# A change to a kernel

A Trainium2 kernel in raw Bass. Each change is traced through the code before it is run; then its result is given, and at the end why.

## The inputs

From the reference program:

~~~python
kernel_name = 'mk_dlrm_tower_d1_rec_r8_c673d0'
~~~

The reference program's inputs, by name, type and shape:

~~~text
dense_ctx: float32 [1024, 16]
ids: int32 [1024, 32]
tbl_0: float32 [1250, 64]
tbl_1: float32 [125000, 64]
tbl_2: float32 [1000, 64]
tbl_3: float32 [1000, 64]
tbl_4: float32 [1250, 64]
tbl_5: float32 [1000, 64]
tbl_6: float32 [1250, 64]
tbl_7: float32 [1000, 64]
tbl_8: float32 [1250, 64]
tbl_9: float32 [1250, 64]
tbl_10: float32 [1250, 64]
tbl_11: float32 [12500, 64]
tbl_12: float32 [125000, 64]
tbl_13: float32 [1250, 64]
tbl_14: float32 [1250, 64]
tbl_15: float32 [1000, 64]
tbl_16: float32 [12500, 64]
tbl_17: float32 [1250, 64]
tbl_18: float32 [1250, 64]
tbl_19: float32 [125000, 64]
tbl_20: float32 [1000, 64]
tbl_21: float32 [1250, 64]
tbl_22: float32 [1000, 64]
tbl_23: float32 [12500, 64]
tbl_24: float32 [1000, 64]
tbl_25: float32 [1000, 64]
tbl_26: float32 [1250, 64]
tbl_27: float32 [1250, 64]
tbl_28: float32 [12500, 64]
tbl_29: float32 [1000, 64]
tbl_30: float32 [1000, 64]
tbl_31: float32 [12500, 64]
W_top1: float32 [208, 512]
b_top1: float32 [512]
W_top2: float32 [512, 256]
b_top2: float32 [256]
W_top3: float32 [256, 1]
L0_rec_W0: float32 [128, 1024]
L0_rec_b0: float32 [128]
L0_rec_W1: float32 [128, 2048]
L0_rec_b1: float32 [128]
~~~

## The kernel

This version passes the check below.

~~~python
import numpy as np
import concourse.bass as bass
import concourse.mybir as mybir
from contextlib import ExitStack
def cin_tower_program(nc, ids, ident, select, w0_fwd, w0_rev, w0_far, w1, b0, b1, dense, wt1a, wt1b, bt1, wt2, bt2,
                      wt3, tables, y):
    fp32 = mybir.dt.float32
    fp32r = mybir.dt.float32r
    bf16 = mybir.dt.bfloat16
    ALU = mybir.AluOpType
    ACT = mybir.ActivationFunctionType
    AX = mybir.AxisListType
    P = 128
    Q = 32
    F = len(tables)
    D = tables[0].shape[1]
    B = y.shape[0]
    G = B // P
    ND = 4
    N = ND * P
    BPG = D // ND
    T = G * BPG
    NR = F // 4
    RT = NR + 1
    CHUNKS = [(0, 2), (2, 4), (4, 6), (6, 8), (8, 9)]
    NC = len(CHUNKS)
    Z0 = NR // 2
    Z1 = 2 * NR
    ZH = Z1 // 2
    WAY_MADE = [("split", 0), ("whole", 2), ("whole", 4), ("low", 0), ("whole", 6)]
    WAY_TAKEN = [2, 4, 6, 0]
    SPLIT = [k for kind, k in WAY_MADE if kind == "split"]
    NSH = len(SPLIT)
    NSP = 2 * NSH
    NH = ZH // 2 - NSH
    ZT = Z0 // 2 + 2 * NH
    NZ = 4
    NS = 2
    PARTS = 3
    PF = PARTS * F
    SPLITS = 4
    DS = D // SPLITS
    BPS = DS // ND
    HID = 64
    J1 = wt1a.shape[1] // P
    J2 = wt2.shape[2] // P
    GATHERED = 16 * F
    with ExitStack() as ctx:
        def sb(name, shape, dt=fp32):
            return ctx.enter_context(nc.sbuf_tensor(name, shape, dt))
        def sem(name):
            return ctx.enter_context(nc.semaphore(name))
        ids_sb = sb("ids_sb", [P, G * F], mybir.dt.int32)
        ident_sb = sb("ident_sb", [P, P], bf16)
        select_sb = sb("select_sb", [PF, RT, P], bf16)
        w0_sb = sb("w0_sb", [P, Z0, P])
        w0r_sb = sb("w0r_sb", [P, Z0, P])
        w0m_sb = sb("w0m_sb", [3 * Q, P])
        w0m_high = sb("w0m_high", [3 * Q, P], fp32r)
        w0m_stack = sb("w0m_stack", [3 * Q, P], fp32r)
        w1_sb = sb("w1_sb", [P, Z1, P])
        b0_sb = sb("b0_sb", [P, 1])
        b1_sb = sb("b1_sb", [P, 1])
        wt1a_sb = sb("wt1a_sb", [P, J1 * P])
        wt1b_sb = sb("wt1b_sb", [P, J1 * P])
        bt1_sb = sb("bt1_sb", [P, J1])
        wt2_sb = sb("wt2_sb", [P, J1, J2 * P])
        bt2_sb = sb("bt2_sb", [P, J2])
        wt3_sb = sb("wt3_sb", [P, J2])
        emb = sb("emb", [P, F, D])
        rest = sb("rest", [P, DS, F])
        parts = sb("parts", [P, 2, D, PF], bf16)
        stage = sb("stage", [P, 2, ND, PF], bf16)
        turned_x = sb("turned_x", [PF, 2, N], bf16)
        feat = sb("feat", [P, 2, RT, N])
        prod = sb("prod", [P, NZ, 2, N])
        full = sb("full", [P, NS, 2, N])
        high = sb("high", [P, NS, 2, N], fp32r)
        low = sb("low", [P, NS, 2, N], fp32r)
        far = sb("far", [Q, 2, N])
        far_stack = sb("far_stack", [3 * Q, 2, N], fp32r)
        w1_high = sb("w1_high", [P, NSP, 2, P], fp32r)
        w1_low = sb("w1_low", [P, NSP, 2, P], fp32r)
        hid = sb("hid", [P, 2, 2, N])
        rel0 = sb("rel0", [P, 2, N])
        rel1 = sb("rel1", [P, 2, N])
        acc0 = sb("acc0", [P, G * N])
        acc1 = sb("acc1", [P, G * N])
        emb_flat = emb[:, :, :].rearrange("p f d -> p (f d)")
        top_a = emb_flat[:, 0:B]
        top_b = emb_flat[:, B:2 * B]
        feat_flat = feat[:, :, :, :].rearrange("p a r n -> p (a r n)")
        h1 = feat_flat[:, 0:J1 * B].rearrange("p (j b) -> p j b", b=B)
        h2 = feat_flat[:, J1 * B:(J1 + J2) * B].rearrange("p (j b) -> p j b", b=B)
        y_sb = feat_flat[0:1, (J1 + J2) * B:(J1 + J2 + 1) * B]
        turn = [ctx.enter_context(nc.psum_tensor(f"turn{i}", [P, 2 * N], fp32)) for i in range(2)]
        turn_x = ctx.enter_context(nc.psum_tensor("turn_x", [P, N], fp32))
        out0 = ctx.enter_context(nc.psum_tensor("out0", [P, N], fp32))
        out1 = [ctx.enter_context(nc.psum_tensor(f"out1_{i}", [P, N], fp32)) for i in range(2)]
        banks = [turn[0][:, 0:N], turn[0][:, N:2 * N], turn[1][:, 0:N], turn[1][:, N:2 * N],
                 turn_x[:, :], out0[:, :], out1[0][:, :], out1[1][:, :]]
        ids_loaded = sem("ids_loaded")
        gathered = sem("gathered")
        split_step = sem("split_step")
        split = sem("split")
        ident_loaded = sem("ident_loaded")
        w0_loaded = sem("w0_loaded")
        w0_summed = sem("w0_summed")
        w0m_rounded = sem("w0m_rounded")
        w0m_split = sem("w0m_split")
        w1_loaded = sem("w1_loaded")
        bias_loaded = sem("bias_loaded")
        top_loaded = sem("top_loaded")
        acc_cleared = sem("acc_cleared")
        staged = sem("staged")
        x_turned = sem("x_turned")
        x_copied = sem("x_copied")
        selected = sem("selected")
        feat_ready = sem("feat_ready")
        prod_ready = sem("prod_ready")
        prod_used = sem("prod_used")
        full_ready = sem("full_ready")
        high_ready = sem("high_ready")
        low_ready = sem("low_ready")
        split_used = sem("split_used")
        far_ready = sem("far_ready")
        far_rounded = sem("far_rounded")
        far_split = sem("far_split")
        far_used = sem("far_used")
        w1_rounded = sem("w1_rounded")
        w1_split = sem("w1_split")
        hid_ready = sem("hid_ready")
        rel0_ready = sem("rel0_ready")
        rel1_ready = sem("rel1_ready")
        pooled0 = sem("pooled0")
        pooled1 = sem("pooled1")
        folded = sem("folded")
        top_sum = sem("top_sum")
        top_act = sem("top_act")
        stored = sem("stored")
        def wait(eng, semaphore, value):
            if not isinstance(value, int) or value > 0:
                eng.wait_ge(semaphore, value)
        def products_before(t):
            return Z0 // 2 + ZT * t
        def steps(eng, step):
            step(0, 0)
            step(1, 1)
            with eng.Fori(1, T // 2 - 2) as pair:
                step(pair * 2, 0)
                step(pair * 2 + 1, 1)
            for t in range(T - 4, T):
                step(t, t % 2)
        def is_last(t):
            return isinstance(t, int) and t == T - 1
        block = ctx.enter_context(nc.Block())
        @block.sync
        def _(sp):
            sp.dma_start(ids_sb[:, :], ids).then_inc(ids_loaded, 16)
            sp.dma_start(ident_sb[:, :], ident).then_inc(ident_loaded, 16)
            sp.dma_start(select_sb[:, :, :], select).then_inc(ident_loaded, 16)
            sp.dma_start(w0_sb[:, :, :], w0_fwd).then_inc(w0_loaded, 16)
            sp.dma_start(w0r_sb[:, :, :], w0_rev).then_inc(w0_loaded, 16)
            sp.dma_start(w0m_sb[:, :], w0_far).then_inc(w0_loaded, 16)
            sp.dma_start(b0_sb[:, :], b0).then_inc(bias_loaded, 16)
            sp.dma_start(b1_sb[:, :], b1).then_inc(bias_loaded, 16)
            sp.dma_start(w1_sb[:, :, :], w1).then_inc(w1_loaded, 16)
            sp.dma_start(wt1a_sb[:, :], wt1a).then_inc(top_loaded, 16)
            sp.dma_start(wt1b_sb[:, :], wt1b).then_inc(top_loaded, 16)
            sp.dma_start(bt1_sb[:, :], bt1).then_inc(top_loaded, 16)
            sp.dma_start(wt2_sb[:, :, :], wt2).then_inc(top_loaded, 16)
            sp.dma_start(bt2_sb[:, :], bt2).then_inc(top_loaded, 16)
            sp.dma_start(wt3_sb[:, :], wt3).then_inc(top_loaded, 16)
            sp.wait_ge(split, SPLITS * G)
            sp.dma_start(top_a[0:HID, :], dense).then_inc(top_loaded, 16)
            sp.wait_ge(top_act, 2 * J1 + 2 * J2 + 2)
            sp.dma_start(y.rearrange("b a -> a b"), y_sb).then_inc(stored, 16)
            sp.wait_ge(stored, 16)
        @block.gpsimd
        def _(pool):
            def gather(g):
                for f in range(F):
                    nc.gpsimd.indirect_dma_start(
                        emb[:, f, :], None, tables[f],
                        bass.IndirectOffsetOnAxis(ap=ids_sb[:, g * F + f:g * F + f + 1], axis=0))\
                        .then_inc(gathered, 16)
            def split_rows(g):
                pool.wait_ge(gathered, GATHERED * (g + 1))
                if g >= 2:
                    pool.wait_ge(staged, BPG * (g - 1))
                for h in range(SPLITS):
                    n = 3 * (g * SPLITS + h)
                    x = emb[:, :, h * DS:(h + 1) * DS].rearrange("p f d -> p d f")
                    p0, p1, p2 = (parts[:, g % 2, h * DS:(h + 1) * DS, F * i:F * i + F] for i in range(PARTS))
                    nc.gpsimd.tensor_copy(p0, x).then_inc(split_step, 1)
                    pool.wait_ge(split_step, n + 1)
                    if g + h > 0:
                        pool.wait_ge(split, g * SPLITS + h)
                    nc.gpsimd.tensor_tensor(rest[:, :, :], x, p0, op=ALU.subtract).then_inc(split_step, 1)
                    pool.wait_ge(split_step, n + 2)
                    nc.gpsimd.tensor_copy(p1, rest[:, :, :]).then_inc(split_step, 1)
                    pool.wait_ge(split_step, n + 3)
                    nc.gpsimd.tensor_tensor(p2, rest[:, :, :], p1, op=ALU.subtract).then_inc(split, 1)
            pool.wait_ge(ids_loaded, 16)
            for g in range(G):
                if g >= 1:
                    pool.wait_ge(split, SPLITS * g)
                gather(g)
                if g == 0:
                    nc.gpsimd.memset(acc0[:, :], 0.0).then_inc(acc_cleared, 1)
                    nc.gpsimd.memset(acc1[:, :], 0.0).then_inc(acc_cleared, 1)
                split_rows(g)
        @block.scalar
        def _(act):
            def stage_block(t, par):
                wait(act, split, t // BPS + 1)
                wait(act, x_turned, t - 1)
                src = bass.AP(parts, (t & (2 * BPG - 1)) * (ND * PF), [[2 * D * PF, P], [1, ND * PF]])
                nc.scalar.activation(stage[:, par, :, :].rearrange("p d s -> p (d s)"), src, ACT.Copy)\
                    .then_inc(staged, 1)
            def copy_x(t, par):
                wait(act, x_turned, t + 1)
                wait(act, selected, NC * (t - 1))
                nc.scalar.activation(turned_x[:, par, :], turn_x[0:PF, :], ACT.Copy).then_inc(x_copied, 1)
            def copy_chunk(t, par, c):
                lo, hi = CHUNKS[c]
                n = (NC * par + c) % 2
                wait(act, selected, NC * t + c + 1)
                nc.scalar.activation(feat[:, par, lo:hi, :],
                                     turn[n][:, 0:(hi - lo) * N].rearrange("p (r n) -> p r n", n=N),
                                     ACT.Copy).then_inc(feat_ready, 1)
            def round_pair(t, way, i):
                m = NSP * t + NSH * way + i
                at = (NSH * way + i) % NS
                wait(act, full_ready, m + 1)
                wait(act, split_used, m - NS + 1)
                nc.scalar.activation(high[:, at, :, :], full[:, at, :, :], ACT.Copy).then_inc(high_ready, 1)
            def round_far(t, par):
                wait(act, far_ready, t + 1)
                wait(act, far_used, t - 1)
                for q in (0, 2):
                    nc.scalar.activation(far_stack[Q * q:Q * q + Q, par, :], far[:, par, :], ACT.Copy)\
                        .then_inc(far_rounded, 1)
            def relu0(t, par):
                wait(act, far_used, t + 1)
                for q in (0, 2):
                    last = nc.scalar.activation(hid[Q * q:Q * q + HID, par, 0, :], out0[0:HID, :],
                                                ACT.Relu, bias=b0_sb[0:HID, :])
                last.then_inc(hid_ready, 1)
                for q in range(4):
                    h = (q + 1) % 2
                    last = nc.scalar.activation(hid[Q * q:Q * q + Q, par, 1, :], out0[Q * h:Q * h + Q, :],
                                                ACT.Relu, bias=b0_sb[Q * h:Q * h + Q, :])
                last.then_inc(hid_ready, 1)
                wait(act, pooled0, t - 1)
                nc.scalar.activation(rel0[HID:P, par, :], out0[HID:P, :], ACT.Relu,
                                     bias=b0_sb[HID:P, :]).then_inc(rel0_ready, 1)
            def relu1(t, par):
                wait(act, split_used, NSP * (t + 1))
                wait(act, pooled1, t - 1)
                nc.scalar.activation(rel1[:, par, :], out1[par][:, :], ACT.Relu,
                                     bias=b1_sb[:, :]).then_inc(rel1_ready, 1)
            stage_block(0, 0)
            stage_block(1, 1)
            copy_x(0, 0)
            copy_x(1, 1)
            for c in range(NC):
                copy_chunk(0, 0, c)
            stage_block(2, 0)
            act.wait_ge(w0_loaded, 48)
            nc.scalar.activation(w0m_high[:, :], w0m_sb[:, :], ACT.Copy).then_inc(w0m_rounded, 1)
            nc.scalar.activation(w0m_stack[0:2 * Q, :], w0m_sb[0:2 * Q, :], ACT.Copy).then_inc(w0m_rounded, 1)
            round_far(0, 0)
            act.wait_ge(w1_loaded, 16)
            for way in range(2):
                for i, k in enumerate(SPLIT):
                    k += way * ZH
                    nc.scalar.activation(w1_high[:, way * NSH + i, :, :], w1_sb[:, k:k + 2, :], ACT.Copy)\
                        .then_inc(w1_rounded, 1)
            act.wait_ge(bias_loaded, 32)
            relu0(0, 0)
            round_pair(0, 0, 0)
            def step(t, par):
                more = not is_last(t)
                if more:
                    wait(act, prod_ready, products_before(t))
                    copy_chunk(t + 1, 1 - par, 0)
                    copy_chunk(t + 1, 1 - par, 1)
                if more:
                    copy_chunk(t + 1, 1 - par, 2)
                if not (isinstance(t, int) and t == 0):
                    relu1(t - 1, 1 - par)
                if more:
                    copy_chunk(t + 1, 1 - par, 3)
                    round_far(t + 1, 1 - par)
                    copy_chunk(t + 1, 1 - par, 4)
                for i in range(NSH):
                    round_pair(t, 1, i)
                if more:
                    relu0(t + 1, 1 - par)
                if not (isinstance(t, int) and t >= T - 2):
                    copy_x(t + 2, par)
                if more:
                    round_pair(t + 1, 0, 0)
                if not (isinstance(t, int) and t >= T - 3):
                    stage_block(t + 3, 1 - par)
            steps(act, step)
            relu1(T - 1, 1)
            act.wait_ge(top_loaded, 16 * 7)
            for half in range(2):
                for j in range(J1):
                    act.wait_ge(top_sum, half * J1 + j + 1)
                    nc.scalar.activation(h1[:, j, half * N:half * N + N], banks[half * J1 + j], ACT.Relu,
                                         bias=bt1_sb[:, j:j + 1]).then_inc(top_act, 1)
            for half in range(2):
                for j in range(J2):
                    act.wait_ge(top_sum, 2 * J1 + half * J2 + j + 1)
                    nc.scalar.activation(h2[:, j, half * N:half * N + N], banks[half * J2 + j], ACT.Relu,
                                         bias=bt2_sb[:, j:j + 1]).then_inc(top_act, 1)
            for half in range(2):
                act.wait_ge(top_sum, 2 * J1 + 2 * J2 + half + 1)
                nc.scalar.activation(y_sb[:, half * N:half * N + N], banks[4 + half][0:1, :], ACT.Copy)\
                    .then_inc(top_act, 1)
        @block.vector
        def _(dve):
            def next_pair(n, at):
                wait(dve, prod_used, n - NZ + 1)
                return prod[:, at % NZ, :, :]
            def twice(tile):
                return bass.AP(tile.tensor, tile.offset, [tile.ap[0], [0, 2], [1, N]])
            def products0(t, par, n, at):
                features = feat[:, par, 0, :]
                for k in range(0, Z0, 2):
                    wait(dve, feat_ready, NC * t + (k + 2) // 2 + 1)
                    z = next_pair(n + k // 2, at + k // 2)
                    nc.vector.tensor_tensor(z, twice(features), feat[:, par, 1 + k:3 + k, :], op=ALU.mult)\
                        .then_inc(prod_ready, 1)
                wait(dve, feat_ready, NC * t + (1 + Z0) // 2 + 1)
                wait(dve, far_split, t - 1)
                nc.vector.tensor_tensor(far[:, par, :], feat[0:Q, par, 0, :], feat[0:Q, par, 1 + Z0, :],
                                        op=ALU.mult).then_inc(far_ready, 1)
            def split_far(t, par):
                wait(dve, far_rounded, 2 * (t + 1))
                wait(dve, far_used, t - 1)
                nc.vector.tensor_tensor(far_stack[Q:2 * Q, par, :], far[:, par, :],
                                        far_stack[0:Q, par, :].bitcast(fp32), op=ALU.subtract)\
                    .then_inc(far_split, 1)
            def products1(t, par, way, n, at):
                wait(dve, hid_ready, 2 * t + way + 1)
                if way == 0:
                    wait(dve, feat_ready, NC * (t + 1))
                hidden = hid[:, par, way, :]
                for kind, k in WAY_MADE:
                    partners = feat[:, par, 1 + k:3 + k, :]
                    if kind == "whole":
                        z = next_pair(n, at)
                        nc.vector.tensor_tensor(z, twice(hidden), partners, op=ALU.mult).then_inc(prod_ready, 1)
                        n, at = n + 1, at + 1
                        continue
                    i = SPLIT.index(k)
                    m = NSP * t + NSH * way + i
                    slot = (NSH * way + i) % NS
                    if kind == "split":
                        wait(dve, low_ready, m - NS + 1)
                        nc.vector.tensor_tensor(full[:, slot, :, :], twice(hidden), partners, op=ALU.mult)\
                            .then_inc(full_ready, 1)
                    else:
                        wait(dve, high_ready, m + 1)
                        wait(dve, split_used, m - NS + 1)
                        nc.vector.tensor_tensor(low[:, slot, :, :], full[:, slot, :, :],
                                                high[:, slot, :, :].bitcast(fp32), op=ALU.subtract)\
                            .then_inc(low_ready, 1)
            def pool0(t, par):
                wait(dve, rel0_ready, t + 1)
                wait(dve, pooled0, t)
                a = acc0[HID:P, bass.ds((t // BPG) * N, N)]
                nc.vector.tensor_tensor(a, a, rel0[HID:P, par, :], op=ALU.add).then_inc(pooled0, 1)
            def pool1(t, par):
                wait(dve, rel1_ready, t + 1)
                wait(dve, pooled1, t)
                a = acc1[:, bass.ds((t // BPG) * N, N)]
                nc.vector.tensor_tensor(a, a, rel1[:, par, :], op=ALU.add).then_inc(pooled1, 1)
            dve.wait_ge(w0_loaded, 48)
            nc.vector.tensor_tensor(w0_sb[:, :, :], w0_sb[:, :, :], w0r_sb[:, :, :], op=ALU.add)\
                .then_inc(w0_summed, 1)
            products0(0, 0, 0, 0)
            dve.wait_ge(w0m_rounded, 2)
            nc.vector.tensor_tensor(w0m_stack[2 * Q:3 * Q, :], w0m_sb[2 * Q:3 * Q, :],
                                    w0m_high[2 * Q:3 * Q, :].bitcast(fp32), op=ALU.subtract)\
                .then_inc(w0m_split, 1)
            split_far(0, 0)
            for way in range(2):
                for i, k in enumerate(SPLIT):
                    j = way * NSH + i
                    dve.wait_ge(w1_rounded, j + 1)
                    k += way * ZH
                    nc.vector.tensor_tensor(w1_low[:, j, :, :], w1_sb[:, k:k + 2, :],
                                            w1_high[:, j, :, :].bitcast(fp32), op=ALU.subtract)\
                        .then_inc(w1_split, 1)
            dve.wait_ge(acc_cleared, 2)
            def step(t, par):
                n = products_before(t)
                at = products_before(par)
                products1(t, par, 0, n, at)
                pool0(t, par)
                n, at = n + NH, at + NH
                if not is_last(t):
                    products0(t + 1, 1 - par, n, at)
                    n, at = n + Z0 // 2, at + Z0 // 2
                if not (isinstance(t, int) and t == 0):
                    pool1(t - 1, 1 - par)
                if not is_last(t):
                    split_far(t + 1, 1 - par)
                products1(t, par, 1, n, at)
            steps(dve, step)
            pool1(T - 1, 1)
            dve.wait_ge(top_loaded, 16 * 7)
            dve.wait_ge(pooled0, T)
            dve.wait_ge(pooled1, T)
            HG = G // 2
            for half in range(2):
                cols = slice(half * HG * N, (half + 1) * HG * N)
                for acc, top, lo in ((acc0, top_a, HID), (acc1, top_b, 0)):
                    nc.vector.tensor_reduce(
                        top[lo:P, half * N:half * N + N].rearrange("p (g b) -> p g b", b=P),
                        acc[lo:P, cols].rearrange("p (g d b) -> p g b d", d=ND, b=P),
                        axis=AX.X, op=ALU.add).then_inc(folded, 1)
        @block.tensor
        def _(pe):
            def turn_parts(t, par):
                wait(pe, staged, t + 1)
                wait(pe, x_copied, t)
                for d in range(ND):
                    last = nc.tensor.matmul(turn_x[0:PF, d * P:d * P + P], stage[:, par, d, :], ident_sb[:, :],
                                            start=True, stop=True)
                last.then_inc(x_turned, 1)
            def select_chunk(t, par, c):
                lo, hi = CHUNKS[c]
                n = (NC * par + c) % 2
                if c == 0:
                    wait(pe, x_copied, t + 1)
                wait(pe, feat_ready, NC * t + c - 1)
                for r in range(lo, hi):
                    last = nc.tensor.matmul(turn[n][:, (r - lo) * N:(r - lo) * N + N], select_sb[:, r, :],
                                            turned_x[:, par, :], start=True, stop=True)
                last.then_inc(selected, 1)
            def layer0(t, par, n, at):
                wait(pe, rel0_ready, t)
                for k in range(Z0):
                    wait(pe, prod_ready, n + k // 2 + 1)
                    last = nc.tensor.matmul(out0[:, :], w0_sb[:, k, :], prod[:, (at + k // 2) % NZ, k % 2, :],
                                            start=(k == 0), stop=False)
                    if k % 2:
                        last.then_inc(prod_used, 1)
                wait(pe, far_rounded, 2 * (t + 1))
                wait(pe, far_split, t + 1)
                nc.tensor.matmul(out0[:, :], w0m_stack[:, :], far_stack[:, par, :], start=False, stop=True)\
                    .then_inc(far_used, 1)
            def layer1(t, par, way, n, at):
                if way == 0:
                    wait(pe, rel1_ready, t - 1)
                for turn_no, k in enumerate(WAY_TAKEN):
                    for half in range(2):
                        c = 2 * turn_no + half
                        if way == 0 and c < NC and not is_last(t):
                            select_chunk(t + 1, 1 - par, c)
                        start = way == 0 and c == 0
                        stop = way == 1 and c == ZH - 1
                        if k not in SPLIT:
                            wait(pe, prod_ready, n + 1)
                            last = nc.tensor.matmul(out1[par][:, :], w1_sb[:, way * ZH + k + half, :],
                                                    prod[:, at % NZ, half, :], start=start, stop=stop)
                            if half:
                                last.then_inc(prod_used, 1)
                                n, at = n + 1, at + 1
                            continue
                        j = NSH * way + SPLIT.index(k)
                        m, slot = NSP * t + j, j % NS
                        wait(pe, high_ready, m + 1)
                        nc.tensor.matmul(out1[par][:, :], w1_high[:, j, half, :], high[:, slot, half, :],
                                         start=start, stop=False)
                        nc.tensor.matmul(out1[par][:, :], w1_low[:, j, half, :], high[:, slot, half, :],
                                         start=False, stop=False)
                        wait(pe, low_ready, m + 1)
                        last = nc.tensor.matmul(out1[par][:, :], w1_high[:, j, half, :], low[:, slot, half, :],
                                                start=False, stop=stop)
                        if half:
                            last.then_inc(split_used, 1)
            pe.wait_ge(ident_loaded, 32)
            turn_parts(0, 0)
            turn_parts(1, 1)
            for c in range(NC):
                select_chunk(0, 0, c)
            pe.wait_ge(w0_summed, 1)
            pe.wait_ge(w0m_split, 1)
            layer0(0, 0, 0, 0)
            pe.wait_ge(w1_loaded, 16)
            pe.wait_ge(w1_split, NSP)
            def step(t, par):
                n = products_before(t)
                at = products_before(par)
                layer1(t, par, 0, n, at)
                n, at = n + NH, at + NH
                if not is_last(t):
                    layer0(t + 1, 1 - par, n, at)
                    n, at = n + Z0 // 2, at + Z0 // 2
                if not (isinstance(t, int) and t >= T - 2):
                    turn_parts(t + 2, par)
                layer1(t, par, 1, n, at)
            steps(pe, step)
            pe.wait_ge(top_loaded, 16 * 7)
            pe.wait_ge(rel1_ready, T)
            for half in range(2):
                cols = slice(half * N, half * N + N)
                pe.wait_ge(folded, 2 * half + 2)
                for j in range(J1):
                    bank = banks[half * J1 + j]
                    nc.tensor.matmul(bank, wt1a_sb[:, j * P:j * P + P], top_a[:, cols], start=True, stop=False)
                    nc.tensor.matmul(bank, wt1b_sb[:, j * P:j * P + P], top_b[:, cols], start=False, stop=True)\
                        .then_inc(top_sum, 1)
            for half in range(2):
                cols = slice(half * N, half * N + N)
                pe.wait_ge(top_act, (half + 1) * J1)
                for j in range(J2):
                    for i in range(J1):
                        last = nc.tensor.matmul(banks[half * J2 + j], wt2_sb[:, i, j * P:j * P + P], h1[:, i, cols],
                                                start=(i == 0), stop=(i == J1 - 1))
                    last.then_inc(top_sum, 1)
            for half in range(2):
                cols = slice(half * N, half * N + N)
                pe.wait_ge(top_act, 2 * J1 + (half + 1) * J2)
                for i in range(J2):
                    last = nc.tensor.matmul(banks[4 + half][0:1, :], wt3_sb[:, i:i + 1], h2[:, i, cols],
                                            start=(i == 0), stop=(i == J2 - 1))
                last.then_inc(top_sum, 1)
def kernel(**inputs):
    import concourse.bacc as _bacc
    from ml_dtypes import bfloat16 as bf16
    from concourse.bass_utils import run_bass_kernel_spmd as _run
    P, F = 128, 32
    x = {k: np.asarray(v) for k, v in inputs.items()}
    B = x["ids"].shape[0]
    G = B // P
    f = np.arange(F)
    def partner(k, q):
        return (f + 4 * k + q) % F
    select = np.zeros((3, F, 9, P), bf16)
    for q in range(4):
        select[:, f, 0, F * q + f] = 1
        for k in range(8):
            select[:, partner(k, q), 1 + k, F * q + f] = 1
    select = select.reshape(3 * F, 9, P)
    w0 = x["L0_rec_W0"].reshape(P, F, F)
    fwd = np.zeros((P, 4, P), np.float32)
    rev = np.zeros((P, 4, P), np.float32)
    far = np.concatenate([w0[:, f, partner(4, 0)].T] * 3)
    w1s = x["L0_rec_W1"].reshape(P, 2, F, F)
    w1 = np.zeros((P, 16, P), np.float32)
    for q in range(4):
        rows = slice(F * q, F * q + F)
        for k in range(8):
            if k < 4:
                fwd[rows, k, :] = w0[:, f, partner(k, q)].T
            if k < 4 and k + q > 0:
                rev[rows, k, :] = w0[:, partner(k, q), f].T
            for way in range(2):
                w1[rows, way * 8 + k, :] = w1s[:, (q + way) % 2, f, partner(k, q)].T
    wt1 = x["W_top1"]
    nd = x["dense_ctx"].shape[1]
    wt1a = np.zeros((P, wt1.shape[1]), np.float32)
    wt1a[0:nd] = wt1[192:192 + nd]
    wt1a[64:128] = wt1[0:64]
    dense = np.zeros((64, B), np.float32)
    dense[0:nd] = x["dense_ctx"].T
    arrays = {
        "ids": x["ids"].reshape(G, P, F).transpose(1, 0, 2).reshape(P, G * F),
        "ident": np.eye(P, dtype=bf16), "select": select,
        "w0_fwd": fwd, "w0_rev": rev, "w0_far": far, "w1": w1,
        "b0": x["L0_rec_b0"].reshape(P, 1), "b1": x["L0_rec_b1"].reshape(P, 1),
        "dense": dense, "wt1a": wt1a, "wt1b": wt1[64:192],
        "bt1": x["b_top1"].reshape(4, P).T,
        "wt2": x["W_top2"].reshape(4, P, 256).transpose(1, 0, 2),
        "bt2": x["b_top2"].reshape(2, P).T,
        "wt3": x["W_top3"].reshape(2, P).T,
    }
    names = list(arrays)
    for i in range(F):
        arrays[f"tbl_{i}"] = x[f"tbl_{i}"]
    nc = _bacc.Bacc("TRN2", target_bir_lowering=False, num_devices=1)
    aps, feed = {}, {}
    for name, a in arrays.items():
        a = np.ascontiguousarray(a)
        feed[f"in_{name}_dram"] = a
        aps[name] = nc.dram_tensor(f"in_{name}_dram", a.shape, mybir.dt.from_np(a.dtype), kind="ExternalInput").ap()
    y = nc.dram_tensor("out_0_dram", (B, 1), mybir.dt.float32, kind="ExternalOutput").ap()
    cin_tower_program(nc, *[aps[n] for n in names], [aps[f"tbl_{i}"] for i in range(F)], y)
    r = _run(nc, [feed], core_ids=[0])
    return r.results[0]["out_0_dram"]
~~~

## The check

Each version is built for the chip and then run in the instruction-level simulator with its race detector on. The run must end, and the outputs must be finite and agree with the reference within bounds. A version can fail by a data race, a semaphore race, a deadlock, NaN or inf, wrong values, a read of memory that it has not written, or a refusal by the build. The simulator fills memory that was never written with NaN and refuses most reads of bytes that still belong to an earlier tile.

## Change 1, to the kernel above

~~~diff
--- before.py
+++ after.py
@@ -2,11 +2,10 @@
 import concourse.bass as bass
 import concourse.mybir as mybir
 from contextlib import ExitStack
-def cin_tower_program(nc, ids, ident, select, w0_fwd, w0_rev, w0_far, w1, b0, b1, dense, wt1a, wt1b, bt1, wt2, bt2,
+def cin_tower_program(nc, ids, ident, w0_fwd, w0_rev, w0_far, w1, b0, b1, dense, wt1a, wt1b, bt1, wt2, bt2,
                       wt3, tables, y):
     fp32 = mybir.dt.float32
     fp32r = mybir.dt.float32r
-    bf16 = mybir.dt.bfloat16
     ALU = mybir.AluOpType
     ACT = mybir.ActivationFunctionType
     AX = mybir.AxisListType
@@ -22,8 +21,7 @@
     T = G * BPG
     NR = F // 4
     RT = NR + 1
-    CHUNKS = [(0, 2), (2, 4), (4, 6), (6, 8), (8, 9)]
-    NC = len(CHUNKS)
+    LOADS = [(0, 3), (3, 7), (7, RT)]
     Z0 = NR // 2
     Z1 = 2 * NR
     ZH = Z1 // 2
@@ -36,14 +34,10 @@
     ZT = Z0 // 2 + 2 * NH
     NZ = 4
     NS = 2
-    PARTS = 3
-    PF = PARTS * F
-    SPLITS = 4
-    DS = D // SPLITS
-    BPS = DS // ND
     HID = 64
     J1 = wt1a.shape[1] // P
     J2 = wt2.shape[2] // P
+    FEAT_LOADED = 16 * 4
     GATHERED = 16 * F
     with ExitStack() as ctx:
         def sb(name, shape, dt=fp32):
@@ -51,8 +45,7 @@
         def sem(name):
             return ctx.enter_context(nc.semaphore(name))
         ids_sb = sb("ids_sb", [P, G * F], mybir.dt.int32)
-        ident_sb = sb("ident_sb", [P, P], bf16)
-        select_sb = sb("select_sb", [PF, RT, P], bf16)
+        ident_sb = sb("ident_sb", [P, P])
         w0_sb = sb("w0_sb", [P, Z0, P])
         w0r_sb = sb("w0r_sb", [P, Z0, P])
         w0m_sb = sb("w0m_sb", [3 * Q, P])
@@ -67,11 +60,9 @@
         wt2_sb = sb("wt2_sb", [P, J1, J2 * P])
         bt2_sb = sb("bt2_sb", [P, J2])
         wt3_sb = sb("wt3_sb", [P, J2])
-        emb = sb("emb", [P, F, D])
-        rest = sb("rest", [P, DS, F])
-        parts = sb("parts", [P, 2, D, PF], bf16)
-        stage = sb("stage", [P, 2, ND, PF], bf16)
-        turned_x = sb("turned_x", [PF, 2, N], bf16)
+        emb = sb("emb", [P, F, 2, D])
+        stage = sb("stage", [P, 2, F, ND])
+        turned_x = sb("turned_x", [P, 2, P])
         feat = sb("feat", [P, 2, RT, N])
         prod = sb("prod", [P, NZ, 2, N])
         full = sb("full", [P, NS, 2, N])
@@ -86,23 +77,21 @@
         rel1 = sb("rel1", [P, 2, N])
         acc0 = sb("acc0", [P, G * N])
         acc1 = sb("acc1", [P, G * N])
-        emb_flat = emb[:, :, :].rearrange("p f d -> p (f d)")
+        emb_flat = emb[:, :, :, :].rearrange("p f a d -> p (f a d)")
         top_a = emb_flat[:, 0:B]
         top_b = emb_flat[:, B:2 * B]
         feat_flat = feat[:, :, :, :].rearrange("p a r n -> p (a r n)")
         h1 = feat_flat[:, 0:J1 * B].rearrange("p (j b) -> p j b", b=B)
         h2 = feat_flat[:, J1 * B:(J1 + J2) * B].rearrange("p (j b) -> p j b", b=B)
         y_sb = feat_flat[0:1, (J1 + J2) * B:(J1 + J2 + 1) * B]
-        turn = [ctx.enter_context(nc.psum_tensor(f"turn{i}", [P, 2 * N], fp32)) for i in range(2)]
         turn_x = ctx.enter_context(nc.psum_tensor("turn_x", [P, N], fp32))
-        out0 = ctx.enter_context(nc.psum_tensor("out0", [P, N], fp32))
+        out0 = [ctx.enter_context(nc.psum_tensor(f"out0_{i}", [P, N], fp32)) for i in range(2)]
         out1 = [ctx.enter_context(nc.psum_tensor(f"out1_{i}", [P, N], fp32)) for i in range(2)]
-        banks = [turn[0][:, 0:N], turn[0][:, N:2 * N], turn[1][:, 0:N], turn[1][:, N:2 * N],
-                 turn_x[:, :], out0[:, :], out1[0][:, :], out1[1][:, :]]
+        spare = [ctx.enter_context(nc.psum_tensor(f"tower_{i}", [P, N], fp32)) for i in range(3)]
+        banks = [x[:, :] for x in spare + [turn_x] + out0 + out1]
+        scratch = nc.dram_tensor("features_by_row", (2 * 2 * F * N,), fp32)
         ids_loaded = sem("ids_loaded")
         gathered = sem("gathered")
-        split_step = sem("split_step")
-        split = sem("split")
         ident_loaded = sem("ident_loaded")
         w0_loaded = sem("w0_loaded")
         w0_summed = sem("w0_summed")
@@ -115,8 +104,8 @@
         staged = sem("staged")
         x_turned = sem("x_turned")
         x_copied = sem("x_copied")
-        selected = sem("selected")
-        feat_ready = sem("feat_ready")
+        x_stored = sem("x_stored")
+        feat_loaded = [sem(f"feat_loaded_{i}") for i in range(len(LOADS))]
         prod_ready = sem("prod_ready")
         prod_used = sem("prod_used")
         full_ready = sem("full_ready")
@@ -158,7 +147,6 @@
         def _(sp):
             sp.dma_start(ids_sb[:, :], ids).then_inc(ids_loaded, 16)
             sp.dma_start(ident_sb[:, :], ident).then_inc(ident_loaded, 16)
-            sp.dma_start(select_sb[:, :, :], select).then_inc(ident_loaded, 16)
             sp.dma_start(w0_sb[:, :, :], w0_fwd).then_inc(w0_loaded, 16)
             sp.dma_start(w0r_sb[:, :, :], w0_rev).then_inc(w0_loaded, 16)
             sp.dma_start(w0m_sb[:, :], w0_far).then_inc(w0_loaded, 16)
@@ -171,64 +159,73 @@
             sp.dma_start(wt2_sb[:, :, :], wt2).then_inc(top_loaded, 16)
             sp.dma_start(bt2_sb[:, :], bt2).then_inc(top_loaded, 16)
             sp.dma_start(wt3_sb[:, :], wt3).then_inc(top_loaded, 16)
-            sp.wait_ge(split, SPLITS * G)
+            def store_x(t, par, made=0):
+                wait(sp, x_copied, t + 1)
+                for copy in range(2):
+                    if copy:
+                        wait(sp, full_ready, made)
+                    dst = bass.AP(scratch, (2 * par + copy) * F * N, [[P, P], [1, P]])
+                    sp.dma_start(dst, turned_x[:, par, :]).then_inc(x_stored, 16)
+            def load_features(t, par, part):
+                lo, hi = LOADS[part]
+                for q in range(4):
+                    rows = slice(Q * q, Q * q + Q)
+                    if lo == 0:
+                        sp.dma_start(feat[rows, par, 0, :], bass.AP(scratch, 2 * par * F * N, [[N, Q], [1, N]]))\
+                            .then_inc(feat_loaded[part], 16)
+                    first = max(lo, 1)
+                    src = bass.AP(scratch, (2 * par * F + 4 * (first - 1) + q) * N,
+                                  [[N, Q], [4 * N, hi - first], [1, N]])
+                    sp.dma_start(feat[rows, par, first:hi, :], src).then_inc(feat_loaded[part], 16)
+            store_x(0, 0)
+            store_x(1, 1)
+            sp.wait_ge(x_stored, 64)
+            for part in range(len(LOADS)):
+                load_features(0, 0, part)
+            def step(t, par):
+                if not is_last(t):
+                    wait(sp, x_stored, 32 * (t + 2))
+                    if isinstance(t, int) and t == T - 2:
+                        sp.wait_ge(full_ready, NSP * t)
+                    load_features(t + 1, 1 - par, 0)
+                    wait(sp, prod_ready, products_before(t) - 1)
+                    load_features(t + 1, 1 - par, 1)
+                    wait(sp, prod_ready, products_before(t))
+                    load_features(t + 1, 1 - par, 2)
+                if not (isinstance(t, int) and t >= T - 2):
+                    store_x(t + 2, par, NSP * (t + 1))
+            steps(sp, step)
+            sp.wait_ge(staged, T)
             sp.dma_start(top_a[0:HID, :], dense).then_inc(top_loaded, 16)
             sp.wait_ge(top_act, 2 * J1 + 2 * J2 + 2)
             sp.dma_start(y.rearrange("b a -> a b"), y_sb).then_inc(stored, 16)
             sp.wait_ge(stored, 16)
         @block.gpsimd
         def _(pool):
-            def gather(g):
+            pool.wait_ge(ids_loaded, 16)
+            for g in range(G):
+                if g >= 2:
+                    pool.wait_ge(staged, BPG * (g - 1))
                 for f in range(F):
                     nc.gpsimd.indirect_dma_start(
-                        emb[:, f, :], None, tables[f],
+                        emb[:, f, g % 2, :], None, tables[f],
                         bass.IndirectOffsetOnAxis(ap=ids_sb[:, g * F + f:g * F + f + 1], axis=0))\
                         .then_inc(gathered, 16)
-            def split_rows(g):
-                pool.wait_ge(gathered, GATHERED * (g + 1))
-                if g >= 2:
-                    pool.wait_ge(staged, BPG * (g - 1))
-                for h in range(SPLITS):
-                    n = 3 * (g * SPLITS + h)
-                    x = emb[:, :, h * DS:(h + 1) * DS].rearrange("p f d -> p d f")
-                    p0, p1, p2 = (parts[:, g % 2, h * DS:(h + 1) * DS, F * i:F * i + F] for i in range(PARTS))
-                    nc.gpsimd.tensor_copy(p0, x).then_inc(split_step, 1)
-                    pool.wait_ge(split_step, n + 1)
-                    if g + h > 0:
-                        pool.wait_ge(split, g * SPLITS + h)
-                    nc.gpsimd.tensor_tensor(rest[:, :, :], x, p0, op=ALU.subtract).then_inc(split_step, 1)
-                    pool.wait_ge(split_step, n + 2)
-                    nc.gpsimd.tensor_copy(p1, rest[:, :, :]).then_inc(split_step, 1)
-                    pool.wait_ge(split_step, n + 3)
-                    nc.gpsimd.tensor_tensor(p2, rest[:, :, :], p1, op=ALU.subtract).then_inc(split, 1)
-            pool.wait_ge(ids_loaded, 16)
-            for g in range(G):
-                if g >= 1:
-                    pool.wait_ge(split, SPLITS * g)
-                gather(g)
                 if g == 0:
                     nc.gpsimd.memset(acc0[:, :], 0.0).then_inc(acc_cleared, 1)
                     nc.gpsimd.memset(acc1[:, :], 0.0).then_inc(acc_cleared, 1)
-                split_rows(g)
+                pool.wait_ge(gathered, GATHERED * (g + 1))
         @block.scalar
         def _(act):
             def stage_block(t, par):
-                wait(act, split, t // BPS + 1)
+                wait(act, gathered, GATHERED * (t // BPG + 1))
                 wait(act, x_turned, t - 1)
-                src = bass.AP(parts, (t & (2 * BPG - 1)) * (ND * PF), [[2 * D * PF, P], [1, ND * PF]])
-                nc.scalar.activation(stage[:, par, :, :].rearrange("p d s -> p (d s)"), src, ACT.Copy)\
-                    .then_inc(staged, 1)
+                src = bass.AP(emb, (t & (2 * BPG - 1)) * ND, [[F * 2 * D, P], [2 * D, F], [1, ND]])
+                nc.scalar.activation(stage[:, par, :, :], src, ACT.Copy).then_inc(staged, 1)
             def copy_x(t, par):
                 wait(act, x_turned, t + 1)
-                wait(act, selected, NC * (t - 1))
-                nc.scalar.activation(turned_x[:, par, :], turn_x[0:PF, :], ACT.Copy).then_inc(x_copied, 1)
-            def copy_chunk(t, par, c):
-                lo, hi = CHUNKS[c]
-                n = (NC * par + c) % 2
-                wait(act, selected, NC * t + c + 1)
-                nc.scalar.activation(feat[:, par, lo:hi, :],
-                                     turn[n][:, 0:(hi - lo) * N].rearrange("p (r n) -> p r n", n=N),
-                                     ACT.Copy).then_inc(feat_ready, 1)
+                wait(act, x_stored, 32 * (t - 1))
+                nc.scalar.activation(turned_x[:, par, :], turn_x[:, 0:P], ACT.Copy).then_inc(x_copied, 1)
             def round_pair(t, way, i):
                 m = NSP * t + NSH * way + i
                 at = (NSH * way + i) % NS
@@ -242,18 +239,19 @@
                     nc.scalar.activation(far_stack[Q * q:Q * q + Q, par, :], far[:, par, :], ACT.Copy)\
                         .then_inc(far_rounded, 1)
             def relu0(t, par):
+                wait(act, prod_ready, products_before(t - 1))
                 wait(act, far_used, t + 1)
                 for q in (0, 2):
-                    last = nc.scalar.activation(hid[Q * q:Q * q + HID, par, 0, :], out0[0:HID, :],
+                    last = nc.scalar.activation(hid[Q * q:Q * q + HID, par, 0, :], out0[par][0:HID, :],
                                                 ACT.Relu, bias=b0_sb[0:HID, :])
                 last.then_inc(hid_ready, 1)
                 for q in range(4):
                     h = (q + 1) % 2
-                    last = nc.scalar.activation(hid[Q * q:Q * q + Q, par, 1, :], out0[Q * h:Q * h + Q, :],
+                    last = nc.scalar.activation(hid[Q * q:Q * q + Q, par, 1, :], out0[par][Q * h:Q * h + Q, :],
                                                 ACT.Relu, bias=b0_sb[Q * h:Q * h + Q, :])
                 last.then_inc(hid_ready, 1)
                 wait(act, pooled0, t - 1)
-                nc.scalar.activation(rel0[HID:P, par, :], out0[HID:P, :], ACT.Relu,
+                nc.scalar.activation(rel0[HID:P, par, :], out0[par][HID:P, :], ACT.Relu,
                                      bias=b0_sb[HID:P, :]).then_inc(rel0_ready, 1)
             def relu1(t, par):
                 wait(act, split_used, NSP * (t + 1))
@@ -264,8 +262,6 @@
             stage_block(1, 1)
             copy_x(0, 0)
             copy_x(1, 1)
-            for c in range(NC):
-                copy_chunk(0, 0, c)
             stage_block(2, 0)
             act.wait_ge(w0_loaded, 48)
             nc.scalar.activation(w0m_high[:, :], w0m_sb[:, :], ACT.Copy).then_inc(w0m_rounded, 1)
@@ -282,18 +278,10 @@
             round_pair(0, 0, 0)
             def step(t, par):
                 more = not is_last(t)
-                if more:
-                    wait(act, prod_ready, products_before(t))
-                    copy_chunk(t + 1, 1 - par, 0)
-                    copy_chunk(t + 1, 1 - par, 1)
-                if more:
-                    copy_chunk(t + 1, 1 - par, 2)
                 if not (isinstance(t, int) and t == 0):
                     relu1(t - 1, 1 - par)
                 if more:
-                    copy_chunk(t + 1, 1 - par, 3)
                     round_far(t + 1, 1 - par)
-                    copy_chunk(t + 1, 1 - par, 4)
                 for i in range(NSH):
                     round_pair(t, 1, i)
                 if more:
@@ -330,12 +318,13 @@
                 return bass.AP(tile.tensor, tile.offset, [tile.ap[0], [0, 2], [1, N]])
             def products0(t, par, n, at):
                 features = feat[:, par, 0, :]
+                wait(dve, feat_loaded[0], 2 * FEAT_LOADED * (t + 1))
                 for k in range(0, Z0, 2):
-                    wait(dve, feat_ready, NC * t + (k + 2) // 2 + 1)
+                    if k == 2:
+                        wait(dve, feat_loaded[1], FEAT_LOADED * (t + 1))
                     z = next_pair(n + k // 2, at + k // 2)
                     nc.vector.tensor_tensor(z, twice(features), feat[:, par, 1 + k:3 + k, :], op=ALU.mult)\
                         .then_inc(prod_ready, 1)
-                wait(dve, feat_ready, NC * t + (1 + Z0) // 2 + 1)
                 wait(dve, far_split, t - 1)
                 nc.vector.tensor_tensor(far[:, par, :], feat[0:Q, par, 0, :], feat[0:Q, par, 1 + Z0, :],
                                         op=ALU.mult).then_inc(far_ready, 1)
@@ -348,7 +337,7 @@
             def products1(t, par, way, n, at):
                 wait(dve, hid_ready, 2 * t + way + 1)
                 if way == 0:
-                    wait(dve, feat_ready, NC * (t + 1))
+                    wait(dve, feat_loaded[2], FEAT_LOADED * (t + 1))
                 hidden = hid[:, par, way, :]
                 for kind, k in WAY_MADE:
                     partners = feat[:, par, 1 + k:3 + k, :]
@@ -427,34 +416,22 @@
                         axis=AX.X, op=ALU.add).then_inc(folded, 1)
         @block.tensor
         def _(pe):
-            def turn_parts(t, par):
+            def turn_features(t, par):
                 wait(pe, staged, t + 1)
                 wait(pe, x_copied, t)
-                for d in range(ND):
-                    last = nc.tensor.matmul(turn_x[0:PF, d * P:d * P + P], stage[:, par, d, :], ident_sb[:, :],
-                                            start=True, stop=True)
-                last.then_inc(x_turned, 1)
-            def select_chunk(t, par, c):
-                lo, hi = CHUNKS[c]
-                n = (NC * par + c) % 2
-                if c == 0:
-                    wait(pe, x_copied, t + 1)
-                wait(pe, feat_ready, NC * t + c - 1)
-                for r in range(lo, hi):
-                    last = nc.tensor.matmul(turn[n][:, (r - lo) * N:(r - lo) * N + N], select_sb[:, r, :],
-                                            turned_x[:, par, :], start=True, stop=True)
-                last.then_inc(selected, 1)
+                nc.tensor.matmul(turn_x[:, 0:P], stage[:, par, :, :].rearrange("p f d -> p (f d)"), ident_sb[:, :],
+                                 start=True, stop=True, is_transpose=True).then_inc(x_turned, 1)
             def layer0(t, par, n, at):
-                wait(pe, rel0_ready, t)
+                wait(pe, rel0_ready, t - 1)
                 for k in range(Z0):
                     wait(pe, prod_ready, n + k // 2 + 1)
-                    last = nc.tensor.matmul(out0[:, :], w0_sb[:, k, :], prod[:, (at + k // 2) % NZ, k % 2, :],
+                    last = nc.tensor.matmul(out0[par][:, :], w0_sb[:, k, :], prod[:, (at + k // 2) % NZ, k % 2, :],
                                             start=(k == 0), stop=False)
                     if k % 2:
                         last.then_inc(prod_used, 1)
                 wait(pe, far_rounded, 2 * (t + 1))
                 wait(pe, far_split, t + 1)
-                nc.tensor.matmul(out0[:, :], w0m_stack[:, :], far_stack[:, par, :], start=False, stop=True)\
+                nc.tensor.matmul(out0[par][:, :], w0m_stack[:, :], far_stack[:, par, :], start=False, stop=True)\
                     .then_inc(far_used, 1)
             def layer1(t, par, way, n, at):
                 if way == 0:
@@ -462,8 +439,6 @@
                 for turn_no, k in enumerate(WAY_TAKEN):
                     for half in range(2):
                         c = 2 * turn_no + half
-                        if way == 0 and c < NC and not is_last(t):
-                            select_chunk(t + 1, 1 - par, c)
                         start = way == 0 and c == 0
                         stop = way == 1 and c == ZH - 1
                         if k not in SPLIT:
@@ -486,11 +461,9 @@
                                                 start=False, stop=stop)
                         if half:
                             last.then_inc(split_used, 1)
-            pe.wait_ge(ident_loaded, 32)
-            turn_parts(0, 0)
-            turn_parts(1, 1)
-            for c in range(NC):
-                select_chunk(0, 0, c)
+            pe.wait_ge(ident_loaded, 16)
+            turn_features(0, 0)
+            turn_features(1, 1)
             pe.wait_ge(w0_summed, 1)
             pe.wait_ge(w0m_split, 1)
             layer0(0, 0, 0, 0)
@@ -505,7 +478,7 @@
                     layer0(t + 1, 1 - par, n, at)
                     n, at = n + Z0 // 2, at + Z0 // 2
                 if not (isinstance(t, int) and t >= T - 2):
-                    turn_parts(t + 2, par)
+                    turn_features(t + 2, par)
                 layer1(t, par, 1, n, at)
             steps(pe, step)
             pe.wait_ge(top_loaded, 16 * 7)
@@ -535,7 +508,6 @@
                 last.then_inc(top_sum, 1)
 def kernel(**inputs):
     import concourse.bacc as _bacc
-    from ml_dtypes import bfloat16 as bf16
     from concourse.bass_utils import run_bass_kernel_spmd as _run
     P, F = 128, 32
     x = {k: np.asarray(v) for k, v in inputs.items()}
@@ -544,12 +516,6 @@
     f = np.arange(F)
     def partner(k, q):
         return (f + 4 * k + q) % F
-    select = np.zeros((3, F, 9, P), bf16)
-    for q in range(4):
-        select[:, f, 0, F * q + f] = 1
-        for k in range(8):
-            select[:, partner(k, q), 1 + k, F * q + f] = 1
-    select = select.reshape(3 * F, 9, P)
     w0 = x["L0_rec_W0"].reshape(P, F, F)
     fwd = np.zeros((P, 4, P), np.float32)
     rev = np.zeros((P, 4, P), np.float32)
@@ -574,7 +540,7 @@
     dense[0:nd] = x["dense_ctx"].T
     arrays = {
         "ids": x["ids"].reshape(G, P, F).transpose(1, 0, 2).reshape(P, G * F),
-        "ident": np.eye(P, dtype=bf16), "select": select,
+        "ident": np.eye(P, dtype=np.float32),
         "w0_fwd": fwd, "w0_rev": rev, "w0_far": far, "w1": w1,
         "b0": x["L0_rec_b0"].reshape(P, 1), "b1": x["L0_rec_b1"].reshape(P, 1),
         "dense": dense, "wt1a": wt1a, "wt1b": wt1[64:192],
~~~

### Trace

1. The diff, in order.
- Signature and constants: `select`, the bf16 parts and `CHUNKS` go. `LOADS = [(0, 3), (3, 7), (7, RT)]` and `FEAT_LOADED = 64` arrive.
- Buffers: `emb` becomes [P,F,2,D], `stage` [P,2,F,ND], `turned_x` [P,2,P]. PSUM becomes `spare`×3, `turn_x`, `out0`×2, `out1`×2. DRAM `scratch` is new.
- Semaphores: `split`, `split_step`, `selected` and `feat_ready` go. `x_stored` and `feat_loaded[0..2]` arrive.
- SP: `store_x`, `load_features` and a step loop.
- Pool: gathers, two slots.
- ACT: `stage_block` and `copy_x` are redone, `copy_chunk` goes, `relu0` gains a `prod_ready` wait.
- DVE: waits move to `feat_loaded`.
- PE: `turn_features` transposes, `layer0` uses `out0[par]`.
- Host: `select` goes and `ident` becomes fp32.

2. Sizes. F=32, N=512, RT=9, Z0=4, ZH=8, NSH=1, NSP=2, NH=3, ZT=8. The banks list implies J1=4, and the two halves imply B=1024, G=8. The old `top_b` needs F·D ≥ 2048, consistent with D=64, giving BPG=16 and T=128. PSUM is eight tensors of 2 KiB, all eight banks. `banks` has 8 entries in a new order, and the top layers start after `rel1_ready >= T`, when every tower bank has been read. The removed bf16 buffers exceed the growth of `emb`.

3. Does the transpose give the right layout? `stage` flattens as column f*4+d, so `turn_x[:, 0:P]` holds row f*4+d, column b. It is fp32 in and fp32 out, 128×128, with the data stationary and the identity moving, which matches the transpose form in the Trainium skill's TensorE page. `store_x` puts partition p at p*128, that is f*512+d*128, so scratch row f is one feature with N entries. The second copy starts F*N later. The largest row read is 31+4*7+3=62, below 64. Every row read was written.

4. Do the loads match the feature order? Row r reads base `4*(first-1)+q`, step 4N: partner f+4k+q with k=r-1, as the old selection did. Part 0 has 8 DMAs, 128 increments, equal to `2 * FEAT_LOADED`. Parts 1 and 2 have 4 each, 64. `products0` reads rows 0-2, then 3-5 after the `feat_loaded[1]` wait at k==2; row 5 for `far` is in part 1. Rows 7 and 8 are covered by `feat_loaded[2]` in `products1`.

5. Emb slots. `(t & 31) * 4` walks 0..127 over the (slot, d) pair. Gather g≥2 waits `staged >= 16*(g-1)`, so group g-2 has been staged. Pool waits `gathered` in full before the next group, so increments of two groups never mix. The dense DMA waits `staged >= T`. The folds write `emb` after `pooled0` and `pooled1` reach T, later than all staging.

6. Is `feat` overwritten too early? `load_features(t+1)` reuses the buffer of t-1.
- Part 0: rows 1-2 are last read by the way-1 split of t-1. `store_x(t+1)` waited `full_ready >= 2*t` on SP, exactly that split. At t=1 it is 2, both splits of step 0.
- Part 1: `products_before(t)-1` covers all but the last "whole" of t-1, which reads rows 7-8. Rows 5-6 were read by the previous one.
- Part 2: `products_before(t)` covers that last one.
The far product precedes these on DVE, and its result fed the hidden values they use.

7. Can scratch be overwritten while being loaded? `store_x(t+2)` needs `x_copied >= t+3`. ACT makes that copy after `round_pair(t, 1, 0)`, which waits for the way-1 full of t. DVE reached it only after `products1(t,0)` passed `feat_loaded[2] >= 64*(t+1)`. All parts of t had landed; closed. For `turned_x`, `copy_x(t)` waits `x_stored >= 32*(t-1)`. Stores 0 and 1 go out together, yet `copy_x(2)` follows `round_far(1)`, which follows load 1, issued after `x_stored >= 64`. Later stores go out only after the earlier store's full count.

8. ACT's removed `prod_ready` wait guarded `hid`. `relu0(t)` now waits `products_before(t-1)`, all products through t-2, the last user of `hid[par]`. For t=0 the value is negative and skipped; for t=1 it is 2. `layer0` waits `rel0_ready >= t-1`, which covers `relu0(t-2)` on the same `out0[par]`.

9. Deadlock at a middle t. SP's second copy in step t waits `full_ready >= 2*(t+1)`. That needs `products0(t+1)`, whose loads SP issued earlier in the same step, and hid(t). PE's `turn_features(t+2)` needs `staged` t+3, made in ACT step t-1, and `x_copied` t+2, also made there. ACT's `copy_x(t+2)` needs that transpose and `x_stored >= 32*(t+1)`, the stores through t, issued in earlier SP steps. `round_pair(t+1,0,0)` needs part 2 of t+1, issued after products of t-1. No cycle appears. At T-2 the extra `full_ready` wait of 2*(T-2) is already met; stores end at T-1.

10. Can two loads in flight confuse one `feat_loaded`? Part 0 of t+2 follows the way-1 full of t, after DVE's part-0 wait for t+1. Part 1 of t+2 follows `products_before(t+1)-1`, which also contains `products0(t+1)`. Part 2 of t+2 follows `products_before(t+1)`, ending at `products1(t,1)`. DVE's wait `feat_loaded[2] >= 64*(t+2)` comes after that. With t=1, load 3 part 2 can be issued before DVE waits for 192, and no consumer has confirmed load 2 part 2.

11. What else lies between? SP issues `store_x(t+2)` after load t+1 part 2, and waits for its full count `x_stored >= 32*(t+3)` before load t+2. The store spans 128 partitions, k=16, so all sixteen SDMA engines post. The Trainium skill's DMA page says a semaphore increment is a strongly ordered write, landing after every earlier write of that engine. The full store count therefore implies that the earlier load's data and increments landed. Whether the race detector credits this order is not shown by the code.

12. Forecast. Values, layout, slots, banks and progress all trace clean. The riskiest new access is DVE's read of rows 7-8 behind `feat_loaded[2]`. The line that closes it is `wait(sp, x_stored, 32 * (t + 2))`, through the store queued between the two loads. A semaphore race there is the remaining risk; passing is somewhat more likely.

Verdict before the run: it passes the check (chance of passing: 60 in 100).

### Result

The version failed with a semaphore race.

~~~text
SemaphoreRace: SP (I-90) increments semaphore 115:feat_loaded_0 from 128 to 144 and is not ordered after DVE (I-1418)'s wait for it >= 128, which can be met by SP (I-73) (incremented it to 16), SP (I-74) (incremented it to 32), SP (I-75) (incremented it to 48), SP (I-76) (incremented it to 64), SP (I-77) (incremented it to 80), SP (I-78) (incremented it to 96), SP (I-79) (incremented it to 112), SP (I-80) (incremented it to 128) and also by SP (I-74) (incremented it to 32), SP (I-75) (incremented it to 48), SP (I-76) (incremented it to 64), SP (I-77) (incremented it to 80), SP (I-78) (incremented it to 96), SP (I-79) (incremented it to 112), SP (I-80) (incremented it to 128) and this update: on hardware the wait may pass after either.
~~~

## Trying a fix

I-73 to I-80 are the eight part 0 DMAs of load 0, 8*16=128. I-90 is the first of load 1. DVE's wait for 128 in `products0(0)` could count it with I-74 to I-80, 7*16+16. The added SP `step(0, 0)` issues `load_features(1, 1, 0)` after `x_stored` 64, which orders neither load 0's increments nor DVE's wait. Step 10 starts at load 2 and misses this. Part 1 of load 1 waits for one product, made before DVE's wait at `k == 2`; part 2 precedes its wait at every t, and between loads 0 and 1 step 11's store gives no such order. A repair must order each load's increments after the previous load's on that semaphore. A wait in `load_features` serves all parts. Stores 0 and 1 share the slip before `copy_x(2)` waits for 32.

~~~diff
--- before.py
+++ after.py
@@ -169,4 +169,5 @@
             def load_features(t, par, part):
                 lo, hi = LOADS[part]
+                wait(sp, feat_loaded[part], (2 if lo == 0 else 1) * FEAT_LOADED * t)
                 for q in range(4):
                     rows = slice(Q * q, Q * q + Q)
@@ -179,4 +180,5 @@
                     sp.dma_start(feat[rows, par, first:hi, :], src).then_inc(feat_loaded[part], 16)
             store_x(0, 0)
+            sp.wait_ge(x_stored, 32)
             store_x(1, 1)
             sp.wait_ge(x_stored, 64)
~~~

Load t now starts each part only after 128*t or 64*t increments have landed, so no later DMA can stand in for one that DVE counts. Store 1 likewise follows store 0's full 32. The new waits depend only on DMAs already issued by SP, so they add no cycle. The remaining risk is a fault this message hid, likely in DRAM scratch reuse or the transpose; the chains traced for both hold, so passing is favoured. Chance of passing: 80 in 100.

The patched version passed the check.

The check confirms the patched version; no chip ran it. The wait in `load_features` cures the fault for all parts and gives up overlap of successive loads of a part. "Stores 0 and 1 share the slip" is false: ACT reaches `copy_x(2)`'s wait through load 1, issued after `x_stored` 64. The extra wait is needless order. "precedes its wait at every t" should read can precede. "A repair must order each load's increments after the previous load's" is too strict: ordering them after DVE's wait for the previous load would also serve. No run tested either hunk alone.

## Why change 1 failed

An increment left out of a wait's count is safe when ordered after the wait or after the increments it counted; load 1's were ordered after neither. The Trainium skill's DMA page gives the chip's side: two in-flight DMAs on one semaphore can fill a wait early, with stale data observed on trn2. On hardware DVE could therefore read stale rows; no hardware run is shown. Before the change, ACT alone incremented `feat_ready`, one copy after another.

The trace in hindsight. Step 10 went wrong. It began at "Part 0 of t+2", so it tested loads 2 onward and never load 1 against load 0. Step 7's "All parts of t had landed" is unproved for part 2: it rests on DVE's wait for `feat_loaded[2]`, which part 2 of the next load could help to fill, at t=0 with no store between the two loads.

Step 11 then used a store between two loads to close the part-2 suspicion that step 10 had raised. Both stores 0 and 1 precede load 0, so no store stands between loads 0 and 1. For later loads its strongly ordered write is an argument about the chip that no run tested, and the step left unsettled whether the check credits it. The patched version does not need it, since SP waits for the earlier load itself.

Step 12 placed the remaining race risk on `feat_loaded[2]` and closed it with `wait(sp, x_stored, 32 * (t + 2))`, which is already met on the first trip. The slots, the banks and the progress of steps 2, 5 and 9 stand.

To carry over. When DMA loads of two buffers count on one semaphore, start with the prologue load and the first loop load: find the wait that makes the second load's issue follow the consumer's wait for the first, or the first load's full count, and check that it is not already met when the first load is issued.
